# Cross-attention block with latent routing and a Gelu feed-forward layer

A Trainium2 kernel in raw Bass, and a series of changes to it. Each change is traced through the code, then its result is given.

The kernel runs three phases in turn: `project` makes queries, keys and values, `attend` computes the attention, and `blend` applies the output projection, the latent routing and the feed-forward layer. Each phase gives every engine its own instruction stream in a Block, and counting semaphores order the accesses between engines and within one engine. In `project` and `blend`, float32 operands are split into a high and a low float32r part, and three matmul passes per 128-row chunk accumulate in a PSUM bank. `attend` walks 8 rounds of 16 steps with 4 head tiles per step; gpsimd and the vector engine subtract the bias, the scalar engine takes exponentials, and `y` goes to `att_d` in two alternating slots. `Kept` and `Ahead` hold buffers and semaphores that outlive a phase.

## The inputs

The reference program's inputs, by name, type and shape:

~~~text
x: float32 [8, 512, 512]
ctx_1024: float32 [8, 512, 512]
fside_1x16xSxS2_0: float32 [1, 16, 512, 512]
mask_Bx1xSxS2_ik1: int32 [8, 1, 512, 512]
L0_xattn_Wq: float32 [512, 512]
L0_xattn_bq: float32 [512]
L0_xattn_Wk: float32 [512, 512]
L0_xattn_bk: float32 [512]
L0_xattn_Wv: float32 [512, 512]
L0_xattn_bv: float32 [512]
L0_xattn_Wo: float32 [512, 512]
L0_xattn_bo: float32 [512]
L0_ffn_W1: float32 [2048, 512]
L0_ffn_W2: float32 [512, 2048]
L0_ffn_ln_g: float32 [512]
L0_ffn_ln_b: float32 [512]
L0_ffn_router_W: float32 [256, 512]
L0_ffn_router_b: float32 [256]
L0_ffn_raw_U: float32 [256, 512]
L0_ffn_raw_V: float32 [256, 512]
L0_ffn_gamma: float32 [1, 1, 512]
~~~

## The kernel

This version passes the check below. Parts that the changes do not touch are left out, as marked.

~~~python
from contextlib import ExitStack
import concourse.bass as bass
from concourse import mybir
P = 128
F32 = mybir.dt.float32
F32R = mybir.dt.float32r
I32 = mybir.dt.int32
ALU = mybir.AluOpType
ACT = mybir.ActivationFunctionType
AX_X = mybir.AxisListType.X
PASSES = ((0, 0), (0, 1), (1, 0))
B, S, D, H = 8, 512, 512, 16
DK = D // H
NT = S // P
NC = D // P
HG = P // DK
FF = 2048
NF = FF // P
NB = 256
NL = NB // P
LN_EPS = 1e-5
UNIT_EPS = 1e-6
TAU = 10.0
MASKED = 1.0e9
QSCALE = -1.0 / float(DK) ** 0.5
def build(nc, x, ctxT, bias, mask, WqT, bq, WkT, bk, WvT, bv, WoT, bo, W1T, W2T,
          ln_g, ln_b, rWT, rb, rawU, rawV, gamma, out):
    q_d, k_d = (nc.dram_tensor(n, (NC * B, P, S), F32, kind="Internal").ap() for n in ("q_d", "k_d"))
    v_d = nc.dram_tensor("v_d", (NC * B, S, P), F32, kind="Internal").ap()
    pos_d = nc.dram_tensor("pos_d", (B, S, S), F32, kind="Internal").ap()
    att_d = nc.dram_tensor("att_d", (NC * B, P, S), F32, kind="Internal").ap()
    wo_d = nc.dram_tensor("wo_d", (2, P, NC * D), F32, kind="Internal").ap()
    wf_d = nc.dram_tensor("wf_d", (NF, P, 4, D), F32, kind="Internal").ap()
    with ExitStack() as top:
        ident = top.enter_context(nc.sbuf_tensor("ident", [P, P], F32))
        ones = top.enter_context(nc.sbuf_tensor("ones", [P, P], F32))
        neg_half = top.enter_context(nc.sbuf_tensor("neg_half", [P, NT], F32))
# ... lines 38 to 43 left out
class Ahead:
    def __init__(self, nc, stack):
        def sb(name, shape):
            return stack.enter_context(nc.sbuf_tensor("h_" + name, shape, F32))
# ... lines 48 to 50 left out
        self.qk_in = [stack.enter_context(nc.semaphore(f"h_qk_in{n}")) for n in range(NT)]
        self.bias_in = [stack.enter_context(nc.semaphore(f"h_bias_in{n}")) for n in range(NT)]
        self.pos_in, self.q_out, self.wf_out = (
            stack.enter_context(nc.semaphore("h_" + n)) for n in ("pos_in", "q_out", "wf_out"))
class Kept:
    def __init__(self, nc, stack):
        def sb(name, shape, dt=F32):
            return stack.enter_context(nc.sbuf_tensor("k_" + name, shape, dt))
        self.wo = [sb("wo_h", [P, NC, D], F32R), sb("wo_l", [P, NC, D], F32R)]
        self.az = sb("az", [P, NT, D])
        self.x1 = sb("x1", [P, 2, NT, D])
        self.bo_r = sb("bo_r", [P, D])
        self.wo_in, self.lat_in, self.bo_in, self.x_in, self.att_in, self.xb_done = (
            stack.enter_context(nc.semaphore("k_" + n))
            for n in ("wo_in", "lat_in", "bo_in", "x_in", "att_in", "xb_done"))
def tokens(ap):
    return ap.rearrange("(t p) n -> p t n", p=P)
def need(eng, semaphore, count):
    if not isinstance(count, int) or count > 0:
        eng.wait_ge(semaphore, count)
def gate(eng, passed):
    eng.sem_inc(passed, 1)
# ... lines 73 to 82 left out
def project(nc, ident, ones, neg_half, x, ctxT, mask, WqT, bq, WkT, bk, WvT, bv, W1T, W2T,
            q_d, k_d, v_d, pos_d, wf_d, bias, WoT, wo_d, ahead):
    NPJ = 3 * NC
    NPB = 4
    with ExitStack() as ctx:
        def sb(name, shape, dt=F32):
            return ctx.enter_context(nc.sbuf_tensor("p_" + name, shape, dt))
        def sem(name):
            return ctx.enter_context(nc.semaphore("p_" + name))
# ... lines 92 to 116 left out
        ps_t = ctx.enter_context(nc.psum_tensor("p_ps_t", [P, NC, S], F32))
        ps_j = ctx.enter_context(nc.psum_tensor("p_ps_j", [P, NPB, D], F32))
# ... lines 119 to 138 left out
        K_AT, V_AT, Q_AT = 0, NC, NC + NT
        NVQ = NT + NC
# ... lines 141 to 146 left out
        def _(sp):
# ... lines 148 to 155 left out
            def load_x(b):
                sp.dma_start(x_raw[:, :, :], tokens(x[b])).then_inc(x_in, 16)
# ... lines 158 to 189 left out
            def body(b, more):
                if b > 0:
                    sp.wait_ge(wf_low, b)
                    load_ff(b)
                if b >= B - 3:
                    load_ahead(b - (B - 3))
                if more:
                    need(sp, cT_low, b)
                    if b == 0:
                        sp.wait_ge(piece_low, 2 * NC)
                    load_c(b + 1)
                    sp.wait_ge(xn_done, NT * (b + 1))
                    load_x(b + 1)
                sp.wait_ge(k_done, NC * (b + 1))
                store_qk(b, k_s, k_d, k_out)
                sp.wait_ge(pos_done, b + 1)
                sp.dma_start(tokens(pos_d[b]), pos[:, :, :]).then_inc(pos_out, 16)
                if more:
                    load_m(b + 1)
                if b == 0:
                    sp.wait_ge(wo_low, 1)
                    store_wo()
                    load_ff(b)
                sp.wait_ge(bank_free, NPB + NVQ * b + NT)
                for c in range(NC):
                    sp.dma_start(tokens(v_d[B * c + b]), v_s[:, :, c * P:(c + 1) * P]).then_inc(v_out, 16)
                if more:
                    sp.wait_ge(bank_free, NPB + NVQ * (b + 1))
                    store_qk(b, q_s, q_d, q_out)
                else:
                    for c in range(NC):
                        if c == NC // 2:
                            sp.wait_ge(wf_low, b + 1)
                            store_ff(b)
                        sp.wait_ge(bank_free, NPB + NVQ * b + NT + c + 1)
                        sp.dma_start(q_d[B * c + b], q_s[:, c, :]).then_inc(q_out, 16)
                if more:
                    sp.wait_ge(wf_low, b + 1)
                    store_ff(b)
            for c in range(NC):
                sp.dma_start(xn[:, c, :], tokens(WkT)[:, c, :]).then_inc(piece_in[c], 16)
                sp.dma_start(c_raw[:, c, :], tokens(ctxT[0])[:, c, :]).then_inc(piece_in[c], 16)
            load_x(0)
            sp.dma_start(bq_c[:, :], bq).then_inc(small_in, 16)
            sp.dma_start(bk_c[:, :], bk).then_inc(small_in, 16)
            sp.dma_start(bv_r[:, :], bv.rearrange("(a n) -> a n", a=1).broadcast_to([P, D])).then_inc(small_in, 16)
            load_weight(0)
            load_weight(1)
            sp.wait_ge(w_low, 1)
# ... lines 239 to 245 left out
        def _(pool):
            pool.memset(ident[:, :], 0.0).then_inc(consts_zeroed, 1)
            pool.memset(ones[:, :], 1.0).then_inc(consts_made, 1)
            pool.memset(neg_half[:, :], -0.5).then_inc(consts_made, 1)
            pool.wait_ge(consts_zeroed, 1)
            pool.affine_select(out=ident[:, :], in_=ident[:, :], compare_op=ALU.not_equal, fill=1.0, base=0,
                               pattern=[[-1, P]], channel_multiplier=1).then_inc(consts_made, 1)
            pool.wait_ge(consts_made, 3)
            def body(b, more):
                pool.wait_ge(var_done, b + 1)
                pool.tensor_tensor(out=rstd[:, :], in0=var_e[:, :], in1=neg_half[:, :], op=ALU.pow) \
                    .then_inc(rstd_done, 1)
                if b == 0:
                    pool.wait_ge(wo_high, 1)
                    pool.tensor_tensor(out=wf_l[:, :, :, :], in0=wf[:, :, :, :], in1=wf_h[:, :, :, :].bitcast(F32),
                                       op=ALU.subtract).then_inc(wo_low, 1)
                pool.wait_ge(wf_high, b + 1)
                if b == 0:
                    pool.wait_ge(wo_out, 32)
                pool.tensor_tensor(out=wf_l[:, :, :, :], in0=wf[:, :, :, :], in1=wf_h[:, :, :, :].bitcast(F32),
                                   op=ALU.subtract).then_inc(wf_low, 1)
            walk(pool, body)
        @block.vector
        def _(dve):
            dve.sem_inc(bank_free, NPB)
            def weight_low(k):
                n, raw, _, _ = staging[k]
                dve.wait_ge(w_high, k + 1)
                dve.tensor_tensor(out=w_l[n][:, :, :], in0=raw, in1=w_h[n][:, :, :].bitcast(F32),
                                  op=ALU.subtract).then_inc(w_low, 1)
            def context_low(b):
                dve.wait_ge(cT_high, b)
                dve.tensor_tensor(out=cT_l[:, :, :], in0=c_raw[:, :, :], in1=cT_h[:, :, :].bitcast(F32),
                                  op=ALU.subtract).then_inc(cT_low, 1)
            def body(b, more):
                dve.wait_ge(x_in, 16 * b + 16)
                for t in range(NT):
                    dve.bn_stats(stats[:, t, :], x_raw[:, t, :]).then_inc(stats_done, 1)
                dve.wait_ge(stats_done, NT * (b + 1))
                gate(dve, passed)
                for t in range(NT):
                    dve.bn_aggr(mv[:, t, :], stats[:, t, :]).then_inc(mv_done, 1)
                dve.wait_ge(mv_done, NT * (b + 1))
                dve.tensor_scalar(var_e[:, :], mv[:, :, 1], LN_EPS, None, ALU.add).then_inc(var_done, 1)
                dve.wait_ge(rstd_done, b + 1)
                for t in range(NT):
                    dve.tensor_scalar(xn[:, t, :], x_raw[:, t, :], mv[:, t, 0:1], rstd[:, t:t + 1],
                                      ALU.subtract, ALU.mult).then_inc(xn_done, 1)
                if b == 0:
                    weight_low(0)
                for c in range(NC):
                    dve.wait_ge(xT_high, NC * b + c + 1)
                    dve.tensor_tensor(out=xT_l[:, c, :], in0=ps_t[:, c, :], in1=xT_h[:, c, :].bitcast(F32),
                                      op=ALU.subtract).then_inc(xT_low, 1)
                if b == 0:
                    weight_low(1)
                    dve.wait_ge(w_low, 2)
                dve.wait_ge(m_in, 16 * b + 16)
                dve.wait_ge(pos_out, 16 * (b + 1))
                dve.tensor_scalar(pos[:, :, :], m_raw[:, :, :], 0.0, MASKED, ALU.is_equal, ALU.mult) \
                    .then_inc(pos_done, 1)
                dve.wait_ge(pos_done, b + 1)
                dve.tensor_reduce(pos_min[:, :], pos[:, :, :], AX_X, ALU.min).then_inc(min_done, 1)
                dve.wait_ge(min_done, b + 1)
                dve.tensor_scalar(q_fac[:, :], pos_min[:, :], 0.0, None, ALU.is_equal).then_inc(fac_done, 1)
                dve.wait_ge(fac_done, b + 1)
                for t in range(NT):
                    dve.tensor_scalar(fac_diag[:, t, :], ident[:, :], q_fac[:, t:t + 1], None, ALU.mult) \
                        .then_inc(diag_done, 1)
                for t in range(NT):
                    n = V_AT + t
                    dve.wait_ge(projected, NPJ * b + n + 1)
                    if t == 0:
                        dve.wait_ge(v_out, 16 * NC * (b + 1))
                    dve.tensor_tensor(out=v_s[:, t, :], in0=ps_j[:, n % NPB, :], in1=bv_r[:, :], op=ALU.add) \
                        .then_inc(bank_free, 1)
                if more:
                    context_low(b + 1)
                dve.wait_ge(fac_row_done, b + 1)
                for c in range(NC):
                    n = Q_AT + c
                    dve.wait_ge(projected, NPJ * b + n + 1)
                    if c == 0:
                        dve.wait_ge(q_out, 16 * (b + 1))
                    dve.scalar_tensor_tensor(out=q_s[:, c, :], in0=ps_j[:, n % NPB, :], scalar=bq_c[:, c:c + 1],
                                             in1=fac_row[:, :], op0=ALU.add, op1=ALU.mult) \
                        .then_inc(bank_free, 1)
            for c in range(NC):
                dve.wait_ge(piece_high, 2 * c + 1)
                dve.tensor_tensor(out=w_l[1][:, c, :], in0=xn[:, c, :], in1=w_h[1][:, c, :].bitcast(F32),
                                  op=ALU.subtract).then_inc(piece_low, 1)
                dve.wait_ge(piece_high, 2 * c + 2)
                dve.tensor_tensor(out=cT_l[:, c, :], in0=c_raw[:, c, :], in1=cT_h[:, c, :].bitcast(F32),
                                  op=ALU.subtract).then_inc(piece_low, 1)
            dve.wait_ge(consts_made, 3)
            dve.tensor_copy(ones_r[:, :], ones[:, :]).then_inc(diag_done, 1)
            dve.wait_ge(small_in, 48)
            walk(dve, body)
        @block.scalar
        def _(act):
            def weight_high(k):
                n, raw, loaded, _ = staging[k]
                act.wait_ge(loaded, 16)
                act.activation(w_h[n][:, :, :], raw, ACT.Copy).then_inc(w_high, 1)
            def context_high(b):
                act.wait_ge(c_in, 16 * b)
                act.activation(cT_h[:, :, :], c_raw[:, :, :], ACT.Copy).then_inc(cT_high, 1)
            def body(b, more):
                if b == 0:
                    weight_high(0)
                act.wait_ge(k_out, 16 * (b + 1))
                for c in range(NC):
                    n = K_AT + c
                    act.wait_ge(projected, NPJ * b + n + 1)
                    act.activation(k_s[:, c, :], ps_j[:, n % NPB, :], ACT.Identity, bias=bk_c[:, c:c + 1]) \
                        .then_inc(k_done, 1)
                for c in range(NC):
                    act.wait_ge(x_turned, NC * b + c + 1)
                    act.activation(xT_h[:, c, :], ps_t[:, c, :], ACT.Copy).then_inc(xT_high, 1)
                if b == 0:
                    weight_high(1)
                    act.wait_ge(wo_in, 16)
                    act.activation(wf_h[:, :, :, :], wf[:, :, :, :], ACT.Copy).then_inc(wo_high, 1)
                if more:
                    act.wait_ge(projected, NPJ * b + V_AT + NT)
                    context_high(b + 1)
                act.wait_ge(fac_turned, b + 1)
                act.activation(fac_row[:, :], ps_t[:, 0, :], ACT.Copy, scale=QSCALE).then_inc(fac_row_done, 1)
                act.wait_ge(wf_in, 64 * (b + 1))
                act.wait_ge(wf_out, 64 * (b + 1))
                act.wait_ge(wo_out, 32)
                act.activation(wf_h[:, :, :, :], wf[:, :, :, :], ACT.Copy).then_inc(wf_high, 1)
            for c in range(NC):
                act.wait_ge(piece_in[c], 32)
                act.activation(w_h[1][:, c, :], xn[:, c, :], ACT.Copy).then_inc(piece_high, 1)
                act.activation(cT_h[:, c, :], c_raw[:, c, :], ACT.Copy).then_inc(piece_high, 1)
            act.wait_ge(small_in, 48)
            walk(act, body)
        @block.tensor
        def _(pe):
            pe.wait_ge(consts_made, 3)
            def body(b, more):
                def product(n, pairs):
                    if n < V_AT:
                        pe.wait_ge(bank_free, NVQ * b + n + 1)
                    elif n < Q_AT:
                        pe.wait_ge(k_done, NC * b + n - V_AT + 1)
                    else:
                        pe.wait_ge(bank_free, NPB + NVQ * b + n - Q_AT + 1)
                    for k, (w, m) in enumerate(pairs):
                        if b == 0 and n == K_AT and k % len(PASSES) == 0:
                            pe.wait_ge(piece_low, 2 * (k // len(PASSES)) + 2)
                        last = pe.matmul(ps_j[:, n % NPB, :], w, m, start=k == 0, stop=k == len(pairs) - 1)
                    last.then_inc(projected, 1)
                def features(w, a, c):
                    cs = slice(c * P, (c + 1) * P)
                    return [(w[m][:, k, cs], a[n][:, k, :]) for k in range(NC) for m, n in PASSES]
                need(pe, cT_low, b)
                for c in range(NC):
                    product(K_AT + c, features((w_h[1], w_l[1]), (cT_h, cT_l), c))
                pe.wait_ge(xn_done, NT * (b + 1))
                for c in range(NC):
                    if c == 0:
                        need(pe, fac_row_done, b)
                    for t in range(NT):
                        last = pe.transpose(ps_t[:, c, t * P:(t + 1) * P], xn[:, t, c * P:(c + 1) * P],
                                            ident[:, :])
                    last.then_inc(x_turned, 1)
                pe.wait_ge(w_low, 1)
                for t in range(NT):
                    ts = slice(t * P, (t + 1) * P)
                    product(V_AT + t, [(a[:, k, ts], w[:, k, :]) for k in range(NC)
                                       for a, w in ((cT_h, w_h[2]), (cT_h, w_l[2]), (cT_l, w_h[2]))])
                pe.wait_ge(diag_done, NT * (b + 1) + 1)
                pe.wait_ge(xT_low, NC * b + 1)
                pe.matmul(ps_t[:, 0, :], ones_r[:, :], fac_diag[:, :, :].rearrange("p t n -> p (t n)"),
                          start=True, stop=True).then_inc(fac_turned, 1)
                pe.wait_ge(w_low, 2)
                pe.wait_ge(xT_low, NC * (b + 1))
                for c in range(NC):
                    product(Q_AT + c, features((w_h[0], w_l[0]), (xT_h, xT_l), c))
            walk(pe, body)
def attend(nc, ident, bias, q_d, k_d, v_d, pos_d, att_d, x, wo_d, bo, rawU, rawV, kept, ahead):
    NG = 4
    GQ = NT
    QR = NG * GQ
    TR = QR * HG
    ROUNDS = NC * B // NG
    NN = 4
    HALF = S // 2
    BANK = (0, 1, 0, 2)
    DVE_NBM = (1, 5, 7, 11)
    with ExitStack() as ctx:
        def sb(name, shape, dt=F32):
            return ctx.enter_context(nc.sbuf_tensor("a_" + name, shape, dt))
        def sem(name):
            return ctx.enter_context(nc.semaphore("a_" + name))
        q, k = ahead.q, ahead.k
        v = sb("v", [P, NG, NT, P])
        pos_more = sb("pos", [P, NG - 1, NT, S])
        bias_more = sb("bias_t", [P, HG, NT - 1, S])
        t_s = sb("t_s", [P, NN, HG, S])
        nmax = sb("nmax", [P, NN, HG])
        pT = sb("pT", [P, 2, HG, NT, HALF])
        total = sb("total", [P, 2, 2, HG])
        rinv = sb("rinv", [P, 2, 2, HG, 1])
        r_cols = sb("r_cols", [P, 2, 2, HG, DK])
        r_rows = sb("r_rows", [P, 2, HALF])
        y = sb("y", [P, 2, S])
        ps_s = ctx.enter_context(nc.psum_tensor("a_ps_s", [P, HG, S], F32))
        ps_t = ctx.enter_context(nc.psum_tensor("a_ps_t", [P, 3, S], F32))
        ps_o = ctx.enter_context(nc.psum_tensor("a_ps_o", [P, HALF], F32))
        qk_in = ahead.qk_in
        v_in = [sem(f"v_in{n}") for n in range(NG)]
        pos_in = [ahead.pos_in] + [sem(f"pos_in{n}") for n in range(1, NG)]
        bias_in = [sem(f"bias_in{t}") for t in range(NT)]
        nbm_pool, nbm_dve = sem("nbm_pool"), sem("nbm_dve")
        scored, summed, exped, turned = sem("scored"), sem("summed"), sem("exped"), sem("turned")
        kept_act, kept_dve, weighed = sem("kept_act"), sem("kept_dve"), sem("weighed")
        inverted, cols_spread = sem("inverted"), sem("cols_spread")
        rows_turned, rows_kept = sem("rows_turned"), sem("rows_kept")
        y_done = sem("y_done")
        y_out = [sem("y_out0"), sem("y_out1")]
        passed = sem("passed")
        def pos_rows(j, qt, end):
            return ahead.pos[:, qt:end, :] if j == 0 else pos_more[:, j - 1, qt:end, :]
        def bias_rows(i, end, qt):
            return ahead.bias[:, i:end, :] if qt == 0 else bias_more[:, i:end, qt - 1, :]
        def wait_bias(eng, hg, qt):
            eng.wait_ge(*((ahead.bias_in[qt], 16) if hg == 0 else (bias_in[qt], 16 * hg)))
        def lagged(g, j, lag):
            return behind(g, j, lag, QR, ROUNDS)
        def half_end(g, j, lag):
            at = lagged(g, j, lag)
            return at if at and at[1] % 2 == 1 else None
        def group(at):
            return NG * at[0] + at[1] // GQ
        def walk(eng, step, last):
            walk_rounds(eng, step, last, QR, ROUNDS)
        def quad(at):
            return QR * at[0] + at[1]
        def half(at):
            return QR // 2 * at[0] + at[1] // 2
        def nbm_by_dve(j, i):
# ... lines 490 to 494 left out
        def tiles(at):
            return HG * (QR * at[0] + at[1])
        block = ctx.enter_context(nc.Block())
        @block.sync
        def _(sp):
# ... lines 500 to 522 left out
            sp.wait_ge(ahead.wf_out, 64 * (B + 1))
            def round_of(g, first):
                for j in range(NG):
                    sp.wait_ge(summed, TR * g + HG * GQ * (j + 1))
# ... lines 527 to 534 left out
            for n in range(2):
                sp.dma_start(kept.wo[n][:, :, :].rearrange("p c n -> p (c n)").bitcast(F32), wo_d[n]).then_inc(kept.wo_in, 16)
            sp.dma_start(kept.x1[:, 0, :, :], tokens(x[0])).then_inc(kept.x_in, 16)
            sp.dma_start(kept.x1[:, 1, 0:NL, :], tokens(rawU)).then_inc(kept.lat_in, 16)
            sp.dma_start(kept.x1[:, 1, NL:2 * NL, :], tokens(rawV)).then_inc(kept.lat_in, 16)
            sp.dma_start(kept.bo_r[:, :], bo.rearrange("(a n) -> a n", a=1).broadcast_to([P, D])).then_inc(kept.bo_in, 16)
            round_of(0, True)
            for g in range(1, ROUNDS - 1):
# ... lines 543 to 545 left out
            store(NG * (ROUNDS - 1) - 1, NG - 1)
            first_last = (NC - 1) * B
            sp.wait_ge(y_out[0], 16 * (first_last // 2 + 2))
            sp.dma_start(kept.az[:, :, :], att_d.rearrange("(c b) p n -> b p c n", c=NC)[0]).then_inc(kept.att_in, 16)
            for j in range(NG):
                store(NG * (ROUNDS - 1) + j, j)
            for n in range(2):
                sp.wait_ge(y_out[n], 16 * (NC * B // 2 + 1))
        @block.gpsimd
        def _(pool):
            def load_bias(hg, qt):
                rows = slice(qt * P, (qt + 1) * P)
                pool.dma_start(bias_rows(0, HG, qt), bias[0, hg * HG:(hg + 1) * HG, rows, :].rearrange("h p n -> p h n")) \
                    .then_inc(bias_in[qt], 16)
            def step(hg, g, j, half):
                b, qt = j // GQ, j % GQ
                if qt == 0:
                    pool.wait_ge(pos_in[b], 16 * g + 16)
                if half == 0 and b == 0:
                    wait_bias(pool, hg, qt)
                n = HG - nbm_by_dve(j, HG - 1)
                for first, end in ((0, n),) if g + j else ((i, i + 1) for i in range(n)):
                    pool.wait_ge(turned, tiles((g, j)) + end)
                    pool.tensor_tensor(out=t_s[:, j % NN, first:end, :],
                                       in0=pos_rows(b, qt, qt + 1).broadcast_to([P, end - first, S]),
                                       in1=bias_rows(first, end, qt), op=ALU.subtract).then_inc(nbm_pool, end - first)
            halves = B // NG
            for hg in range(NC):
                for half in range(halves):
                    g = hg * halves + half
                    for j in range(QR):
                        step(hg, g, j, half)
                        if hg < NC - 1 and half == halves - 1 and j >= QR - GQ:
                            pool.wait_ge(nbm_pool, count(lambda j, i: not nbm_by_dve(j, i), (g, j), HG - 1))
                            load_bias(hg + 1, j % GQ)
            pool.wait_ge(kept.x_in, 16)
            pool.wait_ge(kept.bo_in, 16)
            for t in range(NT):
                pool.tensor_tensor(out=kept.x1[:, 0, t, :], in0=kept.x1[:, 0, t, :], in1=kept.bo_r[:, :], op=ALU.add) \
                    .then_inc(kept.xb_done, 1)
        @block.tensor
        def _(pe):
# ... lines 588 to 658 left out
        def _(dve):
# ... lines 660 to 684 left out
            def step(g, j, more):
# ... lines 686 to 688 left out
                if at := lagged(g, j, 1):
                    keep(at, 1)
                    keep(at, 3)
                if at := half_end(g, j, 1):
                    p = at[1] // 2 % 2
                    dve.wait_ge(exped, tiles(at) + HG)
                    dve.reciprocal(rinv[:, p, :, :, 0], total[:, p, :, :]).then_inc(inverted, 1)
                    dve.wait_ge(inverted, half(at) + 1)
                    need(dve, rows_turned, half(at) - 1)
                    dve.tensor_copy(r_cols[:, p, :, :, :], rinv[:, p, :, :, :].broadcast_to([P, 2, HG, DK])) \
                        .then_inc(cols_spread, 1)
                if at := half_end(g, j, 3):
                    p, h = at[1] // GQ % 2, at[1] % GQ // 2
                    dve.wait_ge(weighed, NT * (half(at) + 1))
                    dve.wait_ge(rows_kept, half(at) + 1)
                    if h == 0:
                        dve.wait_ge(y_out[p], 16 * (NG // 2 * at[0] + at[1] // GQ // 2) + 16)
                    dve.tensor_tensor(out=y[:, p, h * HALF:(h + 1) * HALF], in0=ps_o[:, :], in1=r_rows[:, at[1] // 2 % 2, :],
                                      op=ALU.mult).then_inc(y_done, 1)
            walk(dve, step, 3)
        @block.scalar
        def _(act):
            def keep(at, i):
                act.wait_ge(turned, HG * NN + tiles(at) + i + 1)
                half_free(act, at)
                dst, src = keep_tile(at, i)
                act.activation(dst, src, ACT.Copy).then_inc(kept_act, 1)
            def step(g, j, more):
                at = lagged(g, j, 1)
                if at:
                    keep(at, 0)
                for i in range(HG):
                    if i == 2 and at:
                        keep(at, 2)
                    if more:
                        act.wait_ge(summed, tiles((g, j)) + i + 1)
                        if j % 2 == 0 and i == 0:
                            need(act, inverted, half((g, j)) - 1)
                        act.activation(t_s[:, j % NN, i, :], t_s[:, j % NN, i, :], ACT.Exp, scale=-1.0,
                                       bias=nmax[:, j % NN, i:i + 1], accum_out=total[:, j // 2 % 2, j % 2, i:i + 1]) \
                            .then_inc(exped, 1)
                    if i == 0 and (ended := half_end(g, j, 2)):
                        act.wait_ge(rows_turned, half(ended) + 1)
                        need(act, y_done, half(ended) - 1)
                        act.activation(r_rows[:, ended[1] // 2 % 2, :], ps_s[:, 0, 0:HALF], ACT.Copy) \
                            .then_inc(rows_kept, 1)
            walk(act, step, 2)
def blend(nc, ident, ones, neg_half, x, att_d, ln_g, ln_b, rWT, rb, gamma, wf_d, kept, ahead, out):
    LAG = 2
    NG = 4
    NW = 4
    TURNS = NC + NL
    with ExitStack() as ctx:
        def sb(name, shape, dt=F32):
            return ctx.enter_context(nc.sbuf_tensor("n_" + name, shape, dt))
        def sem(name):
            return ctx.enter_context(nc.semaphore("n_" + name))
        w1 = sb("w1", [P, NW, 2, NC, P], F32R)
        w2 = sb("w2", [P, NW, 2, D], F32R)
        zT = [sb("zT_h", [P, 2, NC, S], F32R), sb("zT_l", [P, 2, NC, S], F32R)]
        g_f = ahead.pos
        g_h, g_l = sb("g_h", [P, NG, S], F32R), sb("g_l", [P, NG, S], F32R)
        x1, az, wo, bo_r = kept.x1, kept.az, kept.wo, kept.bo_r
        aT = [sb("aT_h", [P, NC, S], F32R), sb("aT_l", [P, NC, S], F32R)]
        hT = [sb("hT_h", [P, NL, S], F32R), sb("hT_l", [P, NL, S], F32R)]
        ru = [sb("ru_h", [P, NC, 2 * NB], F32R), sb("ru_l", [P, NC, 2 * NB], F32R)]
        vg = [sb("vg_h", [P, NL, D], F32R), sb("vg_l", [P, NL, D], F32R)]
        r_row = sb("r_row", [P, NB])
        g_c, b_c = sb("g_c", [P, NC]), sb("b_c", [P, NC])
        rc, hl, sel, u, w, ln_w = (a[:, n:n + 2, :].rearrange("p a (b n) -> p (a b) n", n=NB)
                                   for a in (ahead.q, ahead.k, ahead.bias) for n in (0, 2))
# ... lines 760 to 773 left out
        ps_m = ctx.enter_context(nc.psum_tensor("n_ps_m", [P, 2, S], F32))
        ps_h = ctx.enter_context(nc.psum_tensor("n_ps_h", [P, 2, S], F32))
        ps_y = ctx.enter_context(nc.psum_tensor("n_ps_y", [P, NT, D], F32))
# ... lines 777 to 803 left out
        ADD_AT = 5
        O_AT = (6, 7)
        Z_AT = 9
        R_AT = (10, 11, 12)
        FIRST_R = 2
        def h_step(b):
            return 6 if b == 0 else 1
        def att_halves(m):
            return [a[:, 1, :, :] for a in zT] if m == 0 else [a[:, :, :] for a in aT]
        def z_bank(m, c):
            return ps_y[:, c, :] if m == 0 else ps_m[:, c % 2, :]
        def walk(eng, body):
            for b in range(B):
                body(b, b % 2, b < B - 1)
# ... lines 818 to 823 left out
        def _(sp):
            def row(v, n):
                return v.rearrange("(a n) -> a n", a=1).broadcast_to([P, n])
            def load_w1(slot, f):
                sp.dma_start(w1[:, slot, :, :, :].rearrange("p h c n -> p h (c n)").bitcast(F32),
                             wf_d[f][:, 0::2, :]).then_inc(w1_in[slot], 16)
            def load_w2(slot, f):
                sp.dma_start(w2[:, slot, :, :].bitcast(F32), wf_d[f][:, 1::2, :]).then_inc(w2_in[slot], 16)
            def load_att(b):
                sp.dma_start(az[:, :, :], att_d.rearrange("(c b) p n -> b p c n", c=NC)[b]).then_inc(att_in, 16)
            def load_x(b, p):
                sp.dma_start(x1[:, p, :, :], tokens(x[b])).then_inc(x_in, 16)
            def store(b, p):
                sp.wait_ge(y_done, NT * (b + 1))
                sp.dma_start(tokens(out[b]), x1[:, p, :, :]).then_inc(y_out, 16)
            sp.dma_start(rw_f, tokens(rWT)).then_inc(w_in, 16)
            for dst, v, n in ((gam_r, gamma, D), (r_row[:, :], rb, NB)):
                sp.dma_start(dst, row(v, n)).then_inc(rows_in, 16)
            sp.dma_start(g_c[:, :], ln_g).then_inc(rows_in, 16)
            sp.dma_start(b_c[:, :], ln_b).then_inc(rows_in, 16)
            sp.wait_ge(a_low, NC)
            load_att(1)
            sp.wait_ge(xb_done, NT)
            sp.wait_ge(lat_unit, 2 * NL)
            load_x(1, 1)
            for f in range(NW):
                load_w1(f, f)
                load_w2(f, f)
            def body(b, p, more):
                if more and b > 0:
                    sp.wait_ge(turned, TURNS * b + NC)
                    load_att(b + 1)
                for f in range(NF):
                    if more or f < NF - NW:
                        sp.wait_ge(hidden, NF * b + f + 1)
                        load_w1(f % NW, (f + NW) % NF)
                    if block_before(b, f, LAG) and (more or f < NF - LAG):
                        sp.wait_ge(g_used, NF * b + f - LAG + 1)
                        load_w2((f + LAG) % NW, (f + LAG) % NF)
                    if f == 3 and not (isinstance(b, int) and b == 0):
                        store(b - 1, 1 - p)
                    if f == 4 and more and not (isinstance(b, int) and b == 0):
                        sp.wait_ge(y_out, 16 * b)
                        load_x(b + 1, 1 - p)
            walk(sp, body)
            for t in range(NT):
                sp.wait_ge(y_done, NT * (B - 1) + t + 1)
                sp.dma_start(out[B - 1][t * P:(t + 1) * P, :], x1[:, 1, t, :]).then_inc(y_out, 16)
            sp.wait_ge(y_out, 16 * (B - 1 + NT))
        @block.gpsimd
        def _(pool):
            pool.memset(eps_t[:, :], LN_EPS).then_inc(eps_made, 1)
            pool.sem_inc(g_low, NG)
            pool.wait_ge(eps_made, 1)
            def add_bo(m, p, tiles):
                pool.wait_ge(x_in, 16 * m + 16)
                for t in tiles:
                    pool.tensor_tensor(out=x1[:, p, t, :], in0=x1[:, p, t, :], in1=bo_r[:, :], op=ALU.add) \
                        .then_inc(xb_done, 1)
            def roots(m):
                pool.wait_ge(var_done, m + 1)
                pool.tensor_tensor(out=rstd[:, :], in0=var_e[:, :], in1=neg_half[:, :], op=ALU.pow) \
                    .then_inc(rstd_done, 1)
                pool.wait_ge(rstd_done, m + 1)
                pool.tensor_tensor(out=var_z[:, :], in0=rstd[:, :], in1=rstd[:, :], op=ALU.mult).then_inc(vz_done, 1)
                pool.wait_ge(vz_done, 4 * m + 1)
                pool.tensor_tensor(out=var_z[:, :], in0=var_z[:, :], in1=mv[:, :, 1], op=ALU.mult).then_inc(vz_done, 1)
                pool.wait_ge(vz_done, 4 * m + 2)
                pool.tensor_tensor(out=var_z[:, :], in0=var_z[:, :], in1=eps_t[:, :], op=ALU.add).then_inc(vz_done, 1)
                pool.wait_ge(vz_done, 4 * m + 3)
                pool.tensor_tensor(out=rs[:, :], in0=var_z[:, :], in1=neg_half[:, :], op=ALU.pow) \
                    .then_inc(vz_done, 1)
            roots(0)
            add_bo(1, 1, range(NT))
            def body(b, p, more):
                for f in range(NF):
                    n = NF * b + f
                    pool.wait_ge(g_high, n + 1)
                    pool.tensor_tensor(out=g_l[:, f % NG, :], in0=g_f[:, f % NG, :], in1=g_h[:, f % NG, :].bitcast(F32),
                                       op=ALU.subtract).then_inc(g_low, 1)
                    if more and b > 0 and f == ADD_AT:
                        add_bo(b + 1, 1 - p, range(NT))
                    if more and f == O_AT[1]:
                        roots(b + 1)
            walk(pool, body)
# ... lines 909 to 1113 left out
        def _(act):
            def high(n, src, dst):
                act.wait_ge(turned, n)
                act.activation(dst, src, ACT.Copy).then_inc(t_high, 1)
            def z_highs(m, p):
                for c in range(NC):
                    high(TURNS * m + c + 1, z_bank(m, c), zT[0][:, p, c, :])
            def h_highs(m):
                need(act, lat_done, m)
                for c in range(NL):
                    high(TURNS * m + NC + c + 1, ps_m[:, c % 2, :], hT[0][:, c, :])
            def att_high(m):
                act.wait_ge(att_in, 16 * (m + 1))
                if m > 1:
                    act.wait_ge(o_ready, NT * m)
                for c in range(NC):
                    act.activation(att_halves(m)[0][:, c, :], az[:, c, :], ACT.Copy).then_inc(a_high, 1)
            def keep_lat(m, t):
                act.wait_ge(r_read, NT * m + t + 1)
                act.activation(hl[:, t, :], ps_m[:, t % 2, NB:2 * NB], ACT.Copy).then_inc(hl_read, 1)
            def soften(m):
                act.wait_ge(clip_done, m + 1)
# ... lines 1136 to 1144 left out
            att_high(0)
            act.wait_ge(lat_sq, 2 * NL)
            act.activation(nrm_s[:, :], nrm[:, :], ACT.Sqrt).then_inc(lat_root, 1)
            att_high(1)
            z_highs(0, 0)
            def body(b, p, more):
                for f in range(NF):
                    n = NF * b + f
                    act.wait_ge(hidden, n + 1)
                    act.wait_ge(g_low, n + 1)
                    act.activation(g_f[:, f % NG, :], ps_h[:, f % 2, :], ACT.Gelu).then_inc(gelu_done, 1)
                    if isinstance(b, int) and b == 0:
                        if f == FIRST_R:
                            keep_lat(0, 0)
                            keep_lat(0, 1)
                        if f == FIRST_R + 1:
                            keep_lat(0, 2)
                            keep_lat(0, 3)
                            soften(0)
                        if f == FIRST_R + 2:
                            bound(0)
                    if f == h_step(b):
                        h_highs(b)
                    if not more:
                        continue
                    m, q = b + 1, 1 - p
                    if f == 3 and b > 0:
                        att_high(m)
                    if f == Z_AT:
                        z_highs(m, q)
                    if f == R_AT[0]:
                        keep_lat(m, 0)
                    if f == R_AT[1]:
                        keep_lat(m, 1)
                        keep_lat(m, 2)
                    if f == R_AT[2]:
                        keep_lat(m, 3)
                        soften(m)
                    if f == R_AT[2] + 1:
                        bound(m)
# ... lines 1185 to 1290 left out
            def body(b, p, more):
                m, q = b + 1, 1 - p
                for f in range(NF):
                    up(b, p, f)
                    if more and b > 0 and f in O_AT:
                        project_out(m, 2 * O_AT.index(f))
                    if more and f == Z_AT:
                        turn_z(m, 0)
                        turn_z(m, 1)
                    if more and f == R_AT[1]:
                        route(m, q, 1)
                    if more and f == R_AT[2]:
                        route(m, q, 3)
                    if isinstance(b, int) and b == 0 and f in (FIRST_R, FIRST_R + 1):
                        route(0, p, 2 * (f - FIRST_R))
                    if f == h_step(b) and b > 0:
                        turn_h(b, 0)
                        turn_h(b, 1)
                    if f == h_step(b) + 2:
                        latent(b)
                    if at := block_before(b, f, LAG):
                        down(*at)
                    if isinstance(b, int) and b == 0:
                        if f in (FIRST_R, FIRST_R + 1):
                            route(0, p, 2 * (f - FIRST_R) + 1)
                        if f == h_step(b):
                            turn_h(0, 0)
                            turn_h(0, 1)
                    if more and b > 0 and f in O_AT:
                        project_out(m, 2 * O_AT.index(f) + 1)
                    if more and f == Z_AT:
                        turn_z(m, 2)
                        turn_z(m, 3)
                    if more and f == R_AT[0]:
                        route(m, q, 0)
                    if more and f == R_AT[1]:
                        route(m, q, 2)
# ... lines 1328 to 1330 left out
INPUTS = ("x", "ctxT", "bias", "mask", "WqT", "bq", "WkT", "bk", "WvT", "bv", "WoT", "bo", "W1T", "W2T",
          "ln_g", "ln_b", "rWT", "rb", "rawU", "rawV", "gamma")
def kernel(x, ctx_1024, fside_1x16xSxS2_0, mask_Bx1xSxS2_ik1, L0_xattn_Wq, L0_xattn_bq, L0_xattn_Wk, L0_xattn_bk,
# ... lines 1334 to 1350 left out
    for name in INPUTS:
        a = np.ascontiguousarray(given[name])
        arrays["in_" + name] = a
        aps.append(nc.dram_tensor("in_" + name, a.shape, mybir.dt.from_np(a.dtype), kind="ExternalInput").ap())
    out = nc.dram_tensor("out_x", (B, S, D), F32, kind="ExternalOutput").ap()
# ... lines 1356 to 1359 left out
~~~

## The check

Each version is built for the chip and then run in the instruction-level simulator with its race detector on. The run must end, and the outputs must be finite and agree with the reference within bounds. A version can fail by a data race (a PSUM bank conflict among them), a semaphore race, a deadlock, NaN or inf, wrong values, a read of memory that it has not written, or a refusal by the build. The simulator fills memory that was never written with NaN and refuses most reads of bytes that still belong to an earlier tile.

## Change 1, to the kernel above

This one passes the check and is taken as given; a later change starts from it.

~~~diff
--- before.py
+++ after.py
@@ -549,8 +549,6 @@
             sp.dma_start(kept.az[:, :, :], att_d.rearrange("(c b) p n -> b p c n", c=NC)[0]).then_inc(kept.att_in, 16)
             for j in range(NG):
                 store(NG * (ROUNDS - 1) + j, j)
-            for n in range(2):
-                sp.wait_ge(y_out[n], 16 * (NC * B // 2 + 1))
         @block.gpsimd
         def _(pool):
             def load_bias(hg, qt):
~~~

## Change 2, on top of change 1

This one passes the check and is taken as given; later changes start from it.

~~~diff
--- before.py
+++ after.py
@@ -63,6 +63,7 @@
         self.wo_in, self.lat_in, self.bo_in, self.x_in, self.att_in, self.xb_done = (
             stack.enter_context(nc.semaphore("k_" + n))
             for n in ("wo_in", "lat_in", "bo_in", "x_in", "att_in", "xb_done"))
+        self.y_out = [stack.enter_context(nc.semaphore(f"k_y_out{n}")) for n in range(2)]
 def tokens(ap):
     return ap.rearrange("(t p) n -> p t n", p=P)
 def need(eng, semaphore, count):
@@ -251,14 +252,18 @@
             pool.affine_select(out=ident[:, :], in_=ident[:, :], compare_op=ALU.not_equal, fill=1.0, base=0,
                                pattern=[[-1, P]], channel_multiplier=1).then_inc(consts_made, 1)
             pool.wait_ge(consts_made, 3)
-            def body(b, more):
+            def root(b):
                 pool.wait_ge(var_done, b + 1)
                 pool.tensor_tensor(out=rstd[:, :], in0=var_e[:, :], in1=neg_half[:, :], op=ALU.pow) \
                     .then_inc(rstd_done, 1)
+            def body(b, more):
+                if b != 1:
+                    root(b)
                 if b == 0:
                     pool.wait_ge(wo_high, 1)
                     pool.tensor_tensor(out=wf_l[:, :, :, :], in0=wf[:, :, :, :], in1=wf_h[:, :, :, :].bitcast(F32),
                                        op=ALU.subtract).then_inc(wo_low, 1)
+                    root(1)
                 pool.wait_ge(wf_high, b + 1)
                 if b == 0:
                     pool.wait_ge(wo_out, 32)
@@ -441,6 +446,7 @@
         def sem(name):
             return ctx.enter_context(nc.semaphore("a_" + name))
         q, k = ahead.q, ahead.k
+        y = sb("y", [P, 2, S])
         v = sb("v", [P, NG, NT, P])
         pos_more = sb("pos", [P, NG - 1, NT, S])
         bias_more = sb("bias_t", [P, HG, NT - 1, S])
@@ -451,7 +457,6 @@
         rinv = sb("rinv", [P, 2, 2, HG, 1])
         r_cols = sb("r_cols", [P, 2, 2, HG, DK])
         r_rows = sb("r_rows", [P, 2, HALF])
-        y = sb("y", [P, 2, S])
         ps_s = ctx.enter_context(nc.psum_tensor("a_ps_s", [P, HG, S], F32))
         ps_t = ctx.enter_context(nc.psum_tensor("a_ps_t", [P, 3, S], F32))
         ps_o = ctx.enter_context(nc.psum_tensor("a_ps_o", [P, HALF], F32))
@@ -465,7 +470,7 @@
         inverted, cols_spread = sem("inverted"), sem("cols_spread")
         rows_turned, rows_kept = sem("rows_turned"), sem("rows_kept")
         y_done = sem("y_done")
-        y_out = [sem("y_out0"), sem("y_out1")]
+        y_out = kept.y_out
         passed = sem("passed")
         def pos_rows(j, qt, end):
             return ahead.pos[:, qt:end, :] if j == 0 else pos_more[:, j - 1, qt:end, :]
@@ -690,11 +695,8 @@
                 if at := half_end(g, j, 1):
                     p = at[1] // 2 % 2
                     dve.wait_ge(exped, tiles(at) + HG)
+                    need(dve, cols_spread, half(at) - 1)
                     dve.reciprocal(rinv[:, p, :, :, 0], total[:, p, :, :]).then_inc(inverted, 1)
-                    dve.wait_ge(inverted, half(at) + 1)
-                    need(dve, rows_turned, half(at) - 1)
-                    dve.tensor_copy(r_cols[:, p, :, :, :], rinv[:, p, :, :, :].broadcast_to([P, 2, HG, DK])) \
-                        .then_inc(cols_spread, 1)
                 if at := half_end(g, j, 3):
                     p, h = at[1] // GQ % 2, at[1] % GQ // 2
                     dve.wait_ge(weighed, NT * (half(at) + 1))
@@ -713,6 +715,12 @@
                 act.activation(dst, src, ACT.Copy).then_inc(kept_act, 1)
             def step(g, j, more):
                 at = lagged(g, j, 1)
+                if ended := half_end(g, j, 2):
+                    p = ended[1] // 2 % 2
+                    act.wait_ge(inverted, half(ended) + 1)
+                    need(act, rows_turned, half(ended) - 1)
+                    act.activation(r_cols[:, p, :, :, :], rinv[:, p, :, :, :].broadcast_to([P, 2, HG, DK]),
+                                   ACT.Copy).then_inc(cols_spread, 1)
                 if at:
                     keep(at, 0)
                 for i in range(HG):
@@ -725,7 +733,7 @@
                         act.activation(t_s[:, j % NN, i, :], t_s[:, j % NN, i, :], ACT.Exp, scale=-1.0,
                                        bias=nmax[:, j % NN, i:i + 1], accum_out=total[:, j // 2 % 2, j % 2, i:i + 1]) \
                             .then_inc(exped, 1)
-                    if i == 0 and (ended := half_end(g, j, 2)):
+                    if i == 0 and ended:
                         act.wait_ge(rows_turned, half(ended) + 1)
                         need(act, y_done, half(ended) - 1)
                         act.activation(r_rows[:, ended[1] // 2 % 2, :], ps_s[:, 0, 0:HALF], ACT.Copy) \
@@ -741,6 +749,7 @@
             return ctx.enter_context(nc.sbuf_tensor("n_" + name, shape, dt))
         def sem(name):
             return ctx.enter_context(nc.semaphore("n_" + name))
+        hT = [sb("hT_h", [P, NL, S], F32R), sb("hT_l", [P, NL, S], F32R)]
         w1 = sb("w1", [P, NW, 2, NC, P], F32R)
         w2 = sb("w2", [P, NW, 2, D], F32R)
         zT = [sb("zT_h", [P, 2, NC, S], F32R), sb("zT_l", [P, 2, NC, S], F32R)]
@@ -748,7 +757,6 @@
         g_h, g_l = sb("g_h", [P, NG, S], F32R), sb("g_l", [P, NG, S], F32R)
         x1, az, wo, bo_r = kept.x1, kept.az, kept.wo, kept.bo_r
         aT = [sb("aT_h", [P, NC, S], F32R), sb("aT_l", [P, NC, S], F32R)]
-        hT = [sb("hT_h", [P, NL, S], F32R), sb("hT_l", [P, NL, S], F32R)]
         ru = [sb("ru_h", [P, NC, 2 * NB], F32R), sb("ru_l", [P, NC, 2 * NB], F32R)]
         vg = [sb("vg_h", [P, NL, D], F32R), sb("vg_l", [P, NL, D], F32R)]
         r_row = sb("r_row", [P, NB])
@@ -805,7 +813,7 @@
         R_AT = (10, 11, 12)
         FIRST_R = 2
         def h_step(b):
-            return 6 if b == 0 else 1
+            return 7 if b == 0 else 1
         def att_halves(m):
             return [a[:, 1, :, :] for a in zT] if m == 0 else [a[:, :, :] for a in aT]
         def z_bank(m, c):
~~~

## Change 3, on top of change 2

~~~diff
--- before.py
+++ after.py
@@ -230,7 +230,8 @@
             for c in range(NC):
                 sp.dma_start(xn[:, c, :], tokens(WkT)[:, c, :]).then_inc(piece_in[c], 16)
                 sp.dma_start(c_raw[:, c, :], tokens(ctxT[0])[:, c, :]).then_inc(piece_in[c], 16)
-            load_x(0)
+                if c == 1:
+                    load_x(0)
             sp.dma_start(bq_c[:, :], bq).then_inc(small_in, 16)
             sp.dma_start(bk_c[:, :], bk).then_inc(small_in, 16)
             sp.dma_start(bv_r[:, :], bv.rearrange("(a n) -> a n", a=1).broadcast_to([P, D])).then_inc(small_in, 16)
@@ -273,6 +274,14 @@
         @block.vector
         def _(dve):
             dve.sem_inc(bank_free, NPB)
+            def pieces(first, end):
+                for c in range(first, end):
+                    dve.wait_ge(piece_high, 2 * c + 1)
+                    dve.tensor_tensor(out=w_l[1][:, c, :], in0=xn[:, c, :], in1=w_h[1][:, c, :].bitcast(F32),
+                                      op=ALU.subtract).then_inc(piece_low, 1)
+                    dve.wait_ge(piece_high, 2 * c + 2)
+                    dve.tensor_tensor(out=cT_l[:, c, :], in0=c_raw[:, c, :], in1=cT_h[:, c, :].bitcast(F32),
+                                      op=ALU.subtract).then_inc(piece_low, 1)
             def weight_low(k):
                 n, raw, _, _ = staging[k]
                 dve.wait_ge(w_high, k + 1)
@@ -292,6 +301,8 @@
                     dve.bn_aggr(mv[:, t, :], stats[:, t, :]).then_inc(mv_done, 1)
                 dve.wait_ge(mv_done, NT * (b + 1))
                 dve.tensor_scalar(var_e[:, :], mv[:, :, 1], LN_EPS, None, ALU.add).then_inc(var_done, 1)
+                if b == 0:
+                    pieces(NC // 2, NC)
                 dve.wait_ge(rstd_done, b + 1)
                 for t in range(NT):
                     dve.tensor_scalar(xn[:, t, :], x_raw[:, t, :], mv[:, t, 0:1], rstd[:, t:t + 1],
@@ -335,13 +346,7 @@
                     dve.scalar_tensor_tensor(out=q_s[:, c, :], in0=ps_j[:, n % NPB, :], scalar=bq_c[:, c:c + 1],
                                              in1=fac_row[:, :], op0=ALU.add, op1=ALU.mult) \
                         .then_inc(bank_free, 1)
-            for c in range(NC):
-                dve.wait_ge(piece_high, 2 * c + 1)
-                dve.tensor_tensor(out=w_l[1][:, c, :], in0=xn[:, c, :], in1=w_h[1][:, c, :].bitcast(F32),
-                                  op=ALU.subtract).then_inc(piece_low, 1)
-                dve.wait_ge(piece_high, 2 * c + 2)
-                dve.tensor_tensor(out=cT_l[:, c, :], in0=c_raw[:, c, :], in1=cT_h[:, c, :].bitcast(F32),
-                                  op=ALU.subtract).then_inc(piece_low, 1)
+            pieces(0, NC // 2)
             dve.wait_ge(consts_made, 3)
             dve.tensor_copy(ones_r[:, :], ones[:, :]).then_inc(diag_done, 1)
             dve.wait_ge(small_in, 48)
@@ -389,6 +394,20 @@
         @block.tensor
         def _(pe):
             pe.wait_ge(consts_made, 3)
+            for _ in range(8):
+                pe.matmul(ps_t[:, 0, 0:P], ones[:, :], ident[:, :], start=True, stop=True)
+            def first_keys():
+                for k in range(NC):
+                    pe.wait_ge(piece_low, 2 * k + 2)
+                    for c in range(NC):
+                        if k == 0:
+                            pe.wait_ge(bank_free, c + 1)
+                        for m, n in PASSES:
+                            last = pe.matmul(ps_j[:, c, :], (w_h[1], w_l[1])[m][:, k, c * P:(c + 1) * P],
+                                             (cT_h, cT_l)[n][:, k, :], start=k == 0 and m + n == 0,
+                                             stop=k == NC - 1 and m == 1)
+                        if k == NC - 1:
+                            last.then_inc(projected, 1)
             def body(b, more):
                 def product(n, pairs):
                     if n < V_AT:
@@ -398,16 +417,17 @@
                     else:
                         pe.wait_ge(bank_free, NPB + NVQ * b + n - Q_AT + 1)
                     for k, (w, m) in enumerate(pairs):
-                        if b == 0 and n == K_AT and k % len(PASSES) == 0:
-                            pe.wait_ge(piece_low, 2 * (k // len(PASSES)) + 2)
                         last = pe.matmul(ps_j[:, n % NPB, :], w, m, start=k == 0, stop=k == len(pairs) - 1)
                     last.then_inc(projected, 1)
                 def features(w, a, c):
                     cs = slice(c * P, (c + 1) * P)
                     return [(w[m][:, k, cs], a[n][:, k, :]) for k in range(NC) for m, n in PASSES]
                 need(pe, cT_low, b)
-                for c in range(NC):
-                    product(K_AT + c, features((w_h[1], w_l[1]), (cT_h, cT_l), c))
+                if b == 0:
+                    first_keys()
+                else:
+                    for c in range(NC):
+                        product(K_AT + c, features((w_h[1], w_l[1]), (cT_h, cT_l), c))
                 pe.wait_ge(xn_done, NT * (b + 1))
                 for c in range(NC):
                     if c == 0:
@@ -857,6 +877,9 @@
                 load_w2(f, f)
             def body(b, p, more):
                 if more and b > 0:
+                    if b == 1:
+                        for n in range(2):
+                            sp.wait_ge(kept.y_out[n], 16 * (NC * B // 2 + 1))
                     sp.wait_ge(turned, TURNS * b + NC)
                     load_att(b + 1)
                 for f in range(NF):
@@ -1126,6 +1149,9 @@
                     high(TURNS * m + c + 1, z_bank(m, c), zT[0][:, p, c, :])
             def h_highs(m):
                 need(act, lat_done, m)
+                if m == 0:
+                    for n in range(2):
+                        act.wait_ge(kept.y_out[n], 16 * (NC * B // 2 + 1))
                 for c in range(NL):
                     high(TURNS * m + NC + c + 1, ps_m[:, c % 2, :], hT[0][:, c, :])
             def att_high(m):
~~~

The change splits the first `pieces`, loads `x` earlier, adds warm-up matmuls and a chunk-major `first_keys`, and makes `blend` wait on `kept.y_out`. Two things are to be checked: whether `first_keys` accumulates each `ps_j` bank from chunks that `piece_low` shows ready, and whether the vector engine's writes to `xn` are ordered after its reads of `xn` in `pieces(NC // 2, NC)`.

`first_keys` gives each c its own bank `ps_j[:, c, :]` and walks the chunks outermost. `start` is true only for k = 0 and pass (0, 0), so each bank is begun once and takes 12 passes. Chunk k waits for `piece_low` at 2k + 2. `pieces(0, NC // 2)` brings 4 and `pieces(NC // 2, NC)` brings 8, two per chunk in order. The accumulation holds.

The vector engine's instructions up to `var_e` number 14: four in `pieces(0, NC // 2)`, one copy of `ones`, four `bn_stats`, four `bn_aggr`, and `var_e` itself. The fifteenth reads `xn[:, 2, :]` for `w_l[1]`. The writes of `xn` then wait only for `rstd_done`, which gpsimd raises after `var_done`, so they are ordered behind instruction 14. Chunks 0 and 1 were read before that; the write at t = 2 hits `xn[:, 2, :]` with no semaphore after its read: a data race. On a chip the queue is strict FIFO (the Trainium skill, PSUM — Partial Sum Buffer) and five instructions lie between, so a chip would most likely finish the read first; the simulator still asks for a semaphore.

Verdict: it fails with a data race.

Result: the version failed with a data race.

~~~text
RaceCondition: Single-core race (core 0)
WRITE(p_xn) without proper synchronization with prior op READ(p_xn) which is DVE instruction #15, but this WRITE is only synchronized with DVE instructions through #14.
Prior Instruction I-375 : DVE TensorTensor wait:S[p_piece_high]>=5 out=[dt.float32r@p_wk_l_set+1024:[[2048, 128], [1, 512]]] in=[dt.float32@p_xn_set+1024:[[2048, 128], [1, 512]], dt.float32@p_wk_h_set+1024:[[2048, 128], [1, 512]]] op=AluOpType.subtract  update:S[p_piece_low]++1
[cut]
~~~

## Change 4, on top of change 2

~~~diff
--- before.py
+++ after.py
@@ -857,6 +857,9 @@
                 load_w2(f, f)
             def body(b, p, more):
                 if more and b > 0:
+                    if b == 1:
+                        for n in range(2):
+                            sp.wait_ge(kept.y_out[n], 16 * (NC * B // 2 + 1))
                     sp.wait_ge(turned, TURNS * b + NC)
                     load_att(b + 1)
                 for f in range(NF):
@@ -1126,6 +1129,9 @@
                     high(TURNS * m + c + 1, z_bank(m, c), zT[0][:, p, c, :])
             def h_highs(m):
                 need(act, lat_done, m)
+                if m == 0:
+                    for n in range(2):
+                        act.wait_ge(kept.y_out[n], 16 * (NC * B // 2 + 1))
                 for c in range(NL):
                     high(TURNS * m + NC + c + 1, ps_m[:, c % 2, :], hT[0][:, c, :])
             def att_high(m):
~~~

The change adds waits on both `kept.y_out` semaphores in `blend`, on the sync engine before `load_att(2)` and on the scalar engine in `h_highs(0)`. Two things are to be checked: whether every write in `blend` to bytes that held `y` comes after one of these waits, and whether every `att_d` block read before the sync engine's wait has already been stored.

`y` is the first buffer of `attend` and `hT_h` the first of `blend`, both [P, 2, S], 4,096 bytes per partition. `hT_h` is written by `high(...)` inside `h_highs`, and in `h_highs(0)` the new waits stand before the loop on the same engine. They ask for 16 * 17 = 272. The vector engine's first `y_out[p]` wait is for 16 before any store, so 16 is preset; 32 stores over two slots add 256 to each. The value is reached without any work of `blend`, and it means that every store has finished reading `y`.

Two batches of `att_d` are read before the sync engine's wait in `body(1)`. Batch 0 takes groups 0, 8, 16 and 24 behind `y_out[0]` at 16 * 14, which is the preset and 13 stores, 0 to 24. `load_att(1)` takes groups 1, 9, 17 and 25. The vector engine wrote `y` of group 27 only after `y_out[1]` reached 16 * 13 + 16, the stores 1 to 25, and group 27's store precedes `load_att(1)` on the sync engine. `load_att(2)` and later loads follow the full wait.

Verdict: it passes the check.

Result: the version passed the check.

## Change 5, on top of change 2

~~~diff
--- before.py
+++ after.py
@@ -230,7 +230,8 @@
             for c in range(NC):
                 sp.dma_start(xn[:, c, :], tokens(WkT)[:, c, :]).then_inc(piece_in[c], 16)
                 sp.dma_start(c_raw[:, c, :], tokens(ctxT[0])[:, c, :]).then_inc(piece_in[c], 16)
-            load_x(0)
+                if c == 1:
+                    load_x(0)
             sp.dma_start(bq_c[:, :], bq).then_inc(small_in, 16)
             sp.dma_start(bk_c[:, :], bk).then_inc(small_in, 16)
             sp.dma_start(bv_r[:, :], bv.rearrange("(a n) -> a n", a=1).broadcast_to([P, D])).then_inc(small_in, 16)
@@ -273,6 +274,14 @@
         @block.vector
         def _(dve):
             dve.sem_inc(bank_free, NPB)
+            def pieces(first, end):
+                for c in range(first, end):
+                    dve.wait_ge(piece_high, 2 * c + 1)
+                    dve.tensor_tensor(out=w_l[1][:, c, :], in0=xn[:, c, :], in1=w_h[1][:, c, :].bitcast(F32),
+                                      op=ALU.subtract).then_inc(piece_low, 1)
+                    dve.wait_ge(piece_high, 2 * c + 2)
+                    dve.tensor_tensor(out=cT_l[:, c, :], in0=c_raw[:, c, :], in1=cT_h[:, c, :].bitcast(F32),
+                                      op=ALU.subtract).then_inc(piece_low, 1)
             def weight_low(k):
                 n, raw, _, _ = staging[k]
                 dve.wait_ge(w_high, k + 1)
@@ -292,6 +301,8 @@
                     dve.bn_aggr(mv[:, t, :], stats[:, t, :]).then_inc(mv_done, 1)
                 dve.wait_ge(mv_done, NT * (b + 1))
                 dve.tensor_scalar(var_e[:, :], mv[:, :, 1], LN_EPS, None, ALU.add).then_inc(var_done, 1)
+                if b == 0:
+                    pieces(NC // 2, NC)
                 dve.wait_ge(rstd_done, b + 1)
                 for t in range(NT):
                     dve.tensor_scalar(xn[:, t, :], x_raw[:, t, :], mv[:, t, 0:1], rstd[:, t:t + 1],
@@ -335,16 +346,9 @@
                     dve.scalar_tensor_tensor(out=q_s[:, c, :], in0=ps_j[:, n % NPB, :], scalar=bq_c[:, c:c + 1],
                                              in1=fac_row[:, :], op0=ALU.add, op1=ALU.mult) \
                         .then_inc(bank_free, 1)
-            for c in range(NC):
-                dve.wait_ge(piece_high, 2 * c + 1)
-                dve.tensor_tensor(out=w_l[1][:, c, :], in0=xn[:, c, :], in1=w_h[1][:, c, :].bitcast(F32),
-                                  op=ALU.subtract).then_inc(piece_low, 1)
-                dve.wait_ge(piece_high, 2 * c + 2)
-                dve.tensor_tensor(out=cT_l[:, c, :], in0=c_raw[:, c, :], in1=cT_h[:, c, :].bitcast(F32),
-                                  op=ALU.subtract).then_inc(piece_low, 1)
+            pieces(0, NC // 2)
             dve.wait_ge(consts_made, 3)
             dve.tensor_copy(ones_r[:, :], ones[:, :]).then_inc(diag_done, 1)
-            dve.wait_ge(small_in, 48)
             walk(dve, body)
         @block.scalar
         def _(act):
@@ -389,6 +393,20 @@
         @block.tensor
         def _(pe):
             pe.wait_ge(consts_made, 3)
+            for _ in range(8):
+                pe.matmul(ps_t[:, 0, 0:P], ones[:, :], ident[:, :], start=True, stop=True)
+            def first_keys():
+                for k in range(NC):
+                    pe.wait_ge(piece_low, 2 * k + 2)
+                    for c in range(NC):
+                        if k == 0:
+                            pe.wait_ge(bank_free, c + 1)
+                        for m, n in PASSES:
+                            last = pe.matmul(ps_j[:, c, :], (w_h[1], w_l[1])[m][:, k, c * P:(c + 1) * P],
+                                             (cT_h, cT_l)[n][:, k, :], start=k == 0 and m + n == 0,
+                                             stop=k == NC - 1 and m == 1)
+                        if k == NC - 1:
+                            last.then_inc(projected, 1)
             def body(b, more):
                 def product(n, pairs):
                     if n < V_AT:
@@ -398,16 +416,17 @@
                     else:
                         pe.wait_ge(bank_free, NPB + NVQ * b + n - Q_AT + 1)
                     for k, (w, m) in enumerate(pairs):
-                        if b == 0 and n == K_AT and k % len(PASSES) == 0:
-                            pe.wait_ge(piece_low, 2 * (k // len(PASSES)) + 2)
                         last = pe.matmul(ps_j[:, n % NPB, :], w, m, start=k == 0, stop=k == len(pairs) - 1)
                     last.then_inc(projected, 1)
                 def features(w, a, c):
                     cs = slice(c * P, (c + 1) * P)
                     return [(w[m][:, k, cs], a[n][:, k, :]) for k in range(NC) for m, n in PASSES]
                 need(pe, cT_low, b)
-                for c in range(NC):
-                    product(K_AT + c, features((w_h[1], w_l[1]), (cT_h, cT_l), c))
+                if b == 0:
+                    first_keys()
+                else:
+                    for c in range(NC):
+                        product(K_AT + c, features((w_h[1], w_l[1]), (cT_h, cT_l), c))
                 pe.wait_ge(xn_done, NT * (b + 1))
                 for c in range(NC):
                     if c == 0:
@@ -857,6 +876,9 @@
                 load_w2(f, f)
             def body(b, p, more):
                 if more and b > 0:
+                    if b == 1:
+                        for n in range(2):
+                            sp.wait_ge(kept.y_out[n], 16 * (NC * B // 2 + 1))
                     sp.wait_ge(turned, TURNS * b + NC)
                     load_att(b + 1)
                 for f in range(NF):
@@ -1126,6 +1148,9 @@
                     high(TURNS * m + c + 1, z_bank(m, c), zT[0][:, p, c, :])
             def h_highs(m):
                 need(act, lat_done, m)
+                if m == 0:
+                    for n in range(2):
+                        act.wait_ge(kept.y_out[n], 16 * (NC * B // 2 + 1))
                 for c in range(NL):
                     high(TURNS * m + NC + c + 1, ps_m[:, c % 2, :], hT[0][:, c, :])
             def att_high(m):
~~~

The change splits `pieces`, adds `first_keys` and warm-up matmuls, loads `x` earlier, adds `kept.y_out` waits in `blend`, and removes the vector engine's `small_in` wait. Two things are to be checked: whether its reads of `bv_r` and `bq_c` remain ordered after their loads, and whether its writes to `xn` are ordered after the reads of `xn` in `pieces(NC // 2, NC)`.

Three loads of 16 raise `small_in` to 48. The scalar engine still waits for 48 before its `walk`, so its first `k_done` comes after them. The tensor engine's product at n = 4 waits for `k_done` at 1, and the vector engine first reads `bv_r` after `projected` reaches 5. `bq_c` is read later, from `projected` at 9. Both reads stay ordered through those two engines.

`pieces(NC // 2, NC)` reads `xn[:, 2, :]` and `xn[:, 3, :]` after the `var_e` instruction that raises `var_done`. The next wait is `dve.wait_ge(rstd_done, b + 1)`, answered by gpsimd on `var_done` alone, so it covers the vector engine's work through `var_e` and none of these pieces. The loop then writes `xn[:, t, :]`. At t = 0 and 1 the old readers, `pieces(0, NC // 2)`, lie before `var_e`. At t = 2 the write meets the read of `xn[:, 2, :]` that made `w_l[1][:, 2, :]`, with no `piece_low` wait between: a data race. A chip's in-order vector queue has five instructions between the two, so a chip would most likely finish the read first; the simulator still asks for a semaphore.

Verdict: it fails with a data race.

Result: the version failed with a data race.

~~~text
RaceCondition: Single-core race (core 0)
WRITE(p_xn) without proper synchronization with prior op READ(p_xn) which is DVE instruction #15, but this WRITE is only synchronized with DVE instructions through #14.
Prior Instruction I-374 : DVE TensorTensor wait:S[p_piece_high]>=5 out=[dt.float32r@p_wk_l_set+1024:[[2048, 128], [1, 512]]] in=[dt.float32@p_xn_set+1024:[[2048, 128], [1, 512]], dt.float32@p_wk_h_set+1024:[[2048, 128], [1, 512]]] op=AluOpType.subtract  update:S[p_piece_low]++1
[cut]
~~~
